# A change to a kernel

A Trainium2 kernel in Tile. Each change is traced through the code before it is run; then its result is given, and at the end why.

## The inputs

From the reference program:

~~~python
kernel_name = 'mk_gnn_preln_d4_gnn_r8_f90d67'
~~~

The reference program's inputs, by name, type and shape:

~~~text
x: float32 [6250, 128]
src: int32 [100000]
dst: int32 [100000]
edge_type_32: int32 [100000]
edge_weight1: float32 [100000, 1]
L0_gnn_W_fuse: float32 [128, 256]
L0_gnn_b_fuse: float32 [128]
L0_gnn_W_in: float32 [128, 128]
L0_gnn_b_in: float32 [128]
L0_gnn_complex_weight: float32 [65, 2]
L0_gnn_alpha: float32 []
L0_gnn_gamma: float32 [128]
L0_gnn_beta: float32 [128]
L1_gnn_weight: float32 [8, 128, 128]
L1_gnn_w_comp: float32 [32, 8]
L1_gnn_bias_param: float32 [128]
L2_gnn_W_gat: float32 [128, 128]
L2_gnn_att_src: float32 [8, 16]
L2_gnn_att_dst: float32 [8, 16]
L2_gnn_b_gat: float32 [128]
L2_gnn_W1: float32 [128, 512]
L2_gnn_b1: float32 [512]
L2_gnn_W2: float32 [512, 128]
L2_gnn_b2: float32 [128]
L2_gnn_ln1_g: float32 [128]
L2_gnn_ln1_b: float32 [128]
L2_gnn_ln2_g: float32 [128]
L2_gnn_ln2_b: float32 [128]
~~~

## The kernel

This version passes the check below. Parts that the changes do not touch are left out, as marked.

~~~python
from contextlib import ExitStack
import numpy as np
import concourse.bass as bass
import concourse.tile as tile
from concourse import mybir
from concourse._compat import with_exitstack
from concourse.masks import make_identity
F32 = mybir.dt.float32
I32 = mybir.dt.int32
BF16 = mybir.dt.bfloat16
F16 = mybir.dt.float16
AF = mybir.ActivationFunctionType
OP = mybir.AluOpType
AX = mybir.AxisListType
PSUM = bass.MemoryType.PSUM
DVE = mybir.EngineType.DVE
N = 6250
D = 128
E = 100000
P = 125
W = N // P
EC = E // P
CH = 128
NK = (E + W * (CH - 1)) // CH
NS = NK * CH
SF = 8
PAD = 10
R = 32
B = 8
H = 8
C = D // H
FF = 512
FB = FF // D
NF = D // 2 + 1
D0 = D + 8
SW = D + H
K_STEPS = 10
ALPHA = 0.1
EPS = 1e-5
NEG_SLOPE = 0.2
LOADS = 8
FP = 128
FW = 49
FN = FP * FW
GN = 4
GW = FP // GN
NG = FW * GW
GB = (NG + 127) // 128
RL = 16
GMAX = CH - RL + 1
OVR = 6256
EPAD = 512
HG = FW * GN
HB = 8
EP = 125
LL = 782
LP = 128
HALO = 40
LK = LL + HALO
LT = 16
RW = D + 2 * H
ZROW = LP * LK
DUMMY = LP * LL + HALO
BROWS = LP * (LL + 2)
BIG = 1e30
F32R = mybir.dt.float32r
F8 = mybir.dt.float8e4
# ... lines 68 to 79 stand in the diff
def general(ctx: ExitStack, tc: tile.TileContext, a: dict, out: bass.AP, ident):
    nc = tc.nc
    TT, TS, STT = nc.vector.tensor_tensor, nc.vector.tensor_scalar, nc.vector.scalar_tensor_tensor
    const = ctx.enter_context(tc.tile_pool(name="gconst", bufs=1))
    dram = ctx.enter_context(tc.tile_pool(name="gdram", bufs=1, space=bass.MemoryType.DRAM))
    def row_bcast(src, n, parts=P):
        t = const.tile([parts, n], F32, name=f"row_{src.tensor.name}")
        nc.scalar.dma_start(t, bass.AP(tensor=src.tensor, offset=src.offset, ap=[[0, parts], [1, n]]))
        return t
    def column(src, n, blocks=1):
        t = const.tile([n, blocks], F32, name=f"col_{src.tensor.name}")
        nc.scalar.dma_start(t, bass.AP(tensor=src.tensor, offset=src.offset, ap=[[1, n], [n, blocks]]))
        return t
    def nodes(table):
        return table.rearrange("(w p) d -> p w d", p=P)
    def layer_norm(pool, dst, src):
        m = pool.tile([P, W], F32, name="ln_m")
        v = pool.tile([P, W], F32, name="ln_v")
        sq = pool.tile([P, W, D], F32, name="ln_sq")
        nc.vector.tensor_reduce(m, src, AX.X, OP.add)
        TS(m, m, 1.0 / D, None, op0=OP.mult)
        TT(dst, src, m[:, :, None].to_broadcast([P, W, D]), OP.subtract)
        nc.scalar.activation(sq, dst, AF.Square)
        nc.vector.tensor_reduce(v, sq, AX.X, OP.add)
        nc.scalar.activation(v, v, AF.Sqrt, bias=eps[:P], scale=1.0 / D)
        nc.vector.reciprocal(v, v)
        TT(dst, dst, v[:, :, None].to_broadcast([P, W, D]), OP.mult)
    def ln_relu(pool, dst, src):
        layer_norm(pool, dst, src)
        TS(dst, dst, 0.0, None, op0=OP.max)
    def bc_row(row):
        return row[:, None, :].to_broadcast([P, W, row.shape[-1]])
    def leaky(dst, z):
        STT(dst, z, NEG_SLOPE, z, op0=OP.mult, op1=OP.max)
    class Windows:
        def __getitem__(self, k):
            if k % LOADS == 0:
                _, self.values = nc.values_load_multi_w_load_instructions(
                    chunk_win[0:1, k:min(k + LOADS, NK)], engines=[DVE], min_val=0, max_val=W - 1,
                    skip_runtime_bounds_check_because="it counts at most W - 1 window ends")
            return self.values[k % LOADS]
    def gather(tile_, table, idx, k):
        nc.gpsimd.indirect_dma_start(
            out=tile_, out_offset=None, in_=table,
            in_offset=bass.IndirectOffsetOnAxis(ap=idx[:, k:k + 1], axis=0))
    def one_hot(pool, k, weight=None):
        s = pool.tile([CH, P], F32, name="one_hot")
        if weight is None:
            TS(s, node_iota, dst_loc[:, k:k + 1], None, op0=OP.is_equal)
        else:
            TS(s, node_iota, dst_loc[:, k:k + 1], weight[:, k:k + 1], op0=OP.is_equal, op1=OP.mult)
        return s
    def put_at(acc, win, part, op=OP.add):
        at = acc[:, bass.ds(win, 1), :].rearrange("p o d -> p (o d)")
        TT(at, at, part, op)
    def aggregate(acc, table, idx, width, weight=None, tag=""):
        wins = Windows()
        with tc.tile_pool(name=f"rows{tag}", bufs=12) as rp, tc.tile_pool(name=f"hot{tag}", bufs=6) as hp, \
                tc.tile_pool(name=f"agg_ps{tag}", bufs=6, space=PSUM) as ap:
            for k in range(NK):
                win = wins[k]
                rows = rp.tile([CH, width], F32, name="rows")
                gather(rows, table, idx, k)
                ps = ap.tile([P, width], F32, name="part")
                nc.tensor.matmul(ps, one_hot(hp, k, weight), rows, start=True, stop=True)
                put_at(acc, win, ps)
    def transpose_windows(pp, sp, src, w0, n, name):
        ps = pp.tile([D, n, P], F32, name=f"{name}_ps")
        for i in range(n):
            nc.tensor.transpose(ps[:, i, :], src[:, w0 + i, :], ident[:P, :P])
        t = sp.tile([D, n * P], F32, name=name)
        nc.scalar.copy(t, ps.rearrange("d n p -> d (n p)"))
        return t
    blocks = [(w, min(4, W - w)) for w in range(0, W, 4)]
    x = const.tile([P, W, D], F32, name="x")
    eps = const.tile([128, 1], F32, name="eps")
    nc.vector.memset(eps, EPS)
    node_iota = const.tile([CH, P], F32, name="node_iota")
    nc.gpsimd.iota(node_iota, pattern=[[1, P]], base=0, channel_multiplier=0,
                   allow_small_or_imprecise_dtypes=True)
    dst_loc = const.tile([CH, NK], F32, name="dst_loc")
    norm = const.tile([CH, NK], F32, name="norm")
    src_idx = const.tile([CH, NK], I32, name="src_idx")
    rel_idx = const.tile([CH, NK], I32, name="rel_idx")
    dst_idx = const.tile([CH, NK], I32, name="dst_idx")
    chunk_win = const.tile([1, NK], I32, name="chunk_win")
    chunk_end = const.tile([128, W], F32, name="chunk_end")
    dinv = const.tile([P, W], F32, name="dinv")
    slots = dram.tile([NS, SF], F32, name="slots")
# ... lines 169 to 182 left out
    with tc.tile_pool(name="sort", bufs=1) as sp, tc.tile_pool(name="sort2", bufs=2) as sp2, \
# ... lines 184 to 187 left out
        for key in ("dst", "src", "edge_type_32"):
            raw = sp2.tile([P, EC], I32, name="raw")
            nc.sync.dma_start(raw, a[key].rearrange("(p c) -> p c", c=EC))
            if key == "dst":
                nc.vector.tensor_copy(dst_f, raw)
                nc.vector.tensor_copy(pay[:, :, 1], dst_f)
            elif key == "src":
# ... lines 195 to 200 left out
        nc.sync.dma_start(x, nodes(a["x"]))
# ... lines 202 to 208 left out
        TS(win, dst_f, float(P), None, op0=OP.is_ge)
# ... lines 210 to 224 left out
        before = sp.tile([P, P], F32, name="before")
        nc.gpsimd.memset(before, 1.0)
        nc.gpsimd.affine_select(before, before, pattern=[[1, P]], compare_op=OP.is_gt, fill=0.0,
                                base=0, channel_multiplier=-1)
        row_base = pp.tile([P, W], F32, name="row_base")
        nc.tensor.matmul(row_base, before, total, start=True, stop=True)
        count = pp.tile([128, W], F32, name="count")
        nc.tensor.matmul(count, ones[:, :128], total, start=True, stop=True)
        n_chunk_i = sp.tile([128, W], I32, name="n_chunk_i")
        TS(n_chunk_i, count, float(CH - 1), None, op0=OP.add)
        TS(n_chunk_i, n_chunk_i, 7, None, op0=OP.arith_shift_right)
# ... lines 236 to 241 left out
        TT(base, chunk_end[:P], n_chunk[:P], OP.subtract)
# ... lines 243 to 248 left out
        pos_i = sp.tile([P, EC], I32, name="pos_i")
        nc.vector.tensor_copy(pos_i, pos)
        lane = sp.tile([P, EC], I32, name="lane")
        TS(lane, pos_i, CH - 1, None, op0=OP.bitwise_and)
        TS(pos_i, pos_i, 7, None, op0=OP.arith_shift_right)
        row_i = sp.tile([P, EC], I32, name="row_i")
# ... lines 255 to 261 left out
        with tc.tile_pool(name="prep", bufs=1) as qp, tc.tile_pool(name="prep_ps", bufs=1, space=PSUM) as pq:
            ln_relu(qp, h[:, :, :D], x)
            nc.vector.memset(h[:, :, D:], 1.0)
            nc.sync.dma_start(nodes(table0), h)
# ... lines 266 to 325 left out
    with tc.tile_pool(name="l0b", bufs=1) as bp, tc.tile_pool(name="l0w", bufs=2) as wp:
# ... lines 327 to 330 left out
        TS(dinv, cnt, 1.0, None, op0=OP.add)
# ... lines 332 to 334 left out
        TS(rc, cnt, 1.0, None, op0=OP.max)
# ... lines 336 to 338 left out
        with tc.tile_pool(name="l0ps", bufs=2, space=PSUM) as pp:
# ... lines 340 to 360 left out
            TT(sh, beta, sh, OP.subtract)
# ... lines 362 to 368 left out
    with tc.tile_pool(name="l1", bufs=1) as bp:
        acc = bp.tile([P, W, D], F32, name="acc1")
        with tc.tile_pool(name="l1h", bufs=1) as l1h, tc.tile_pool(name="l1w", bufs=2) as wp, \
# ... lines 372 to 391 left out
        aggregate(acc, table1, rel_idx, D, weight=norm, tag="1")
# ... lines 393 to 396 left out
    with tc.tile_pool(name="l2", bufs=1) as lp:
# ... lines 398 to 404 left out
        rows2 = {key: row_bcast(a[f"L2_gnn_{key}"], D)
                 for key in ("att_src", "att_dst", "b_gat", "b2", "ln1_g", "ln1_b", "ln2_g", "ln2_b")}
        with tc.tile_pool(name="l2a", bufs=1) as l2a:
# ... lines 408 to 413 left out
            with tc.tile_pool(name="l2h", bufs=1) as l2h, tc.tile_pool(name="l2w", bufs=2) as wp, \
# ... lines 415 to 428 left out
                nc.sync.dma_start(nodes(table2), hw)
# ... lines 430 to 441 left out
                nc.sync.dma_start(nodes(table2s), mx)
            wins = Windows()
            with tc.tile_pool(name="mrows", bufs=12) as rp, tc.tile_pool(name="mhot", bufs=6) as hp, \
                    tc.tile_pool(name="mdiag", bufs=3) as dp, tc.tile_pool(name="mps", bufs=3, space=PSUM) as ap:
                for k in range(NK):
                    win = wins[k]
                    rows = rp.tile([CH, H], F32, name="mrow")
                    gather(rows, table2s, src_idx, k)
# ... lines 450 to 460 left out
            TS(mx, mx, shift_c, None, op0=OP.subtract)
# ... lines 462 to 464 left out
            nc.sync.dma_start(nodes(table2d), dm)
            TT(mx, a_s, a_d, OP.add)
            leaky(a_d, mx)
            TT(a_d, a_d, dm[:, :, H:], OP.subtract)
# ... lines 469 to 473 left out
        with tc.tile_pool(name="grows", bufs=12) as rp, tc.tile_pool(name="ghot", bufs=6) as hp, \
                tc.tile_pool(name="gsm", bufs=6) as sp, tc.tile_pool(name="gps", bufs=6, space=PSUM) as ap:
            for k in range(NK):
# ... lines 477 to 479 left out
                gather(ends, table2d, dst_idx, k)
                gather(rows, table2, src_idx, k)
# ... lines 482 to 484 left out
                TT(z, z, ends[:, H:], OP.subtract)
# ... lines 486 to 494 left out
        with tc.tile_pool(name="l2f", bufs=1) as fp, tc.tile_pool(name="l2fw", bufs=2) as wp, \
# ... lines 496 to 524 left out
    with tc.tile_pool(name="l3", bufs=1) as lp:
# ... lines 526 to 533 left out
        nc.sync.dma_start(nodes(table3), acc)
        TS(h, h, ALPHA, None, op0=OP.mult)
        with tc.For_i(0, K_STEPS, 1):
            aggregate(acc, table3, src_idx, D, tag="3")
            for w0 in range(0, W, 10):
# ... lines 539 to 542 left out
                nc.sync.dma_start(nodes(table3)[:, ws], acc[:, ws])
        STT(x.rearrange("p w d -> p (w d)"), xk.rearrange("p w d -> p (w d)"), 0.0,
            x.rearrange("p w d -> p (w d)"), op0=OP.max, op1=OP.add)
        nc.sync.dma_start(nodes(out), x)
# ... lines 547 to 551 left out
        for at, stage in reversed(list(enumerate(stages))):
            if 0 <= turn - at < n:
                stage(turn - at)
def _fast(ctx, tc, a, out, pre):
    nc = tc.nc
    TT, TS, STT = nc.vector.tensor_tensor, nc.vector.tensor_scalar, nc.vector.scalar_tensor_tensor
    ident, eps, deg = pre["ident"], pre["eps"], pre["deg"]
    P, W = FP, FW
    const = ctx.enter_context(tc.tile_pool(name="fconst", bufs=1))
    dram = ctx.enter_context(tc.tile_pool(name="fdram", bufs=1, space=bass.MemoryType.DRAM))
# ... lines 562 to 571 left out
    def nodes(table):
        return table.rearrange("(w p) d -> p w d", p=P)
# ... lines 574 to 598 left out
    def gather(tile_, table, idx, k):
        nc.gpsimd.indirect_dma_start(
            out=tile_, out_offset=None, in_=table,
            in_offset=bass.IndirectOffsetOnAxis(ap=idx[:, k:k + 1], axis=0))
# ... lines 603 to 613 left out
    end_row = const.tile([P, W], I32, name="end_row")
    begin_row = const.tile([P, W], I32, name="begin_row")
    src_e = const.tile([LP, LE], I32, name="src_e")
    same_e = const.tile([LP, LE], F32, name="same_e")
    end_e = const.tile([P, TW], I32, name="end_e")
    carry_e = const.tile([P, TW], I32, name="carry_e")
# ... lines 620 to 624 left out
    x_kept = dram.tile([FN, D], F32, name="x_kept")
    z_at = [dram.tile([FN, D], F32, name=f"z_at{i}") for i in range(2)]
    z_first = dram.tile([FN, D], F32, name="z_first")
    scan3 = dram.tile([LP * LE + 1, D], F32, name="scan3")
    carry3 = dram.tile([LP + 1, D], F32, name="carry3")
    adj = dram.tile([DW, P, W * P], F8, name="adj")
# ... lines 631 to 636 left out
    TS(dinv, deg, 1.0, None, op0=OP.add)
    nc.scalar.activation(dinv, dinv, AF.Sqrt)
    nc.vector.reciprocal(dinv, dinv)
    TS(rc, deg, 1.0, None, op0=OP.max)
# ... lines 641 to 643 left out
    src_l = late.tile([LP, LK], I32, name="lane_src")
    norm_l = late.tile([LP, LK], F32, name="lane_norm")
    rel_l = late.tile([LP, LK], I32, name="rel_l")
    same = late.tile([LP, LK], F32, name="same")
    NT = (LK + LT - 1) // LT
    cut = late.tile([LP, NT, LT + 1], F32, name="cut")
    reach = {step: late.tile([LP, LK], F32, name=f"reach{step}") for step in (1, 2, 4, 8)}
# ... lines 651 to 670 left out
    nc.sync.dma_start(x[:, :full, :], nodes(a["x"][0:full * P, :]))
    nc.sync.dma_start(x[:tail, full, :], a["x"][full * P:N, :])
    with tc.tile_pool(name="csr_k", bufs=1) as sp, tc.tile_pool(name="csr_kps", bufs=2, space=PSUM) as pp2:
# ... lines 674 to 678 left out
        row_i = sp.tile([128, GB], I32, name="p_row")
        nc.vector.tensor_copy(row_i, gstart)
        TS(row_i, row_i, 4, None, op0=OP.arith_shift_right)
        got = sp.tile([128, GB, CH], I32, name="p_got")
        for b in range(GB):
            nc.gpsimd.indirect_dma_start(
                out=got[:, b, :], out_offset=None, in_=overlap,
# ... lines 686 to 689 left out
        flat = got.rearrange("p b c -> p (b c)")
        cols = [128, GB, CH]
        t_i = sp.tile(cols, I32, name="p_ti")
        loc = sp.tile(cols, F32, name="p_loc")
        ok = sp.tile(cols, F32, name="p_ok")
        key = sp.tile(cols, F32, name="p_key")
        fl = lambda t: t.rearrange("p b c -> p (b c)")
        TS(fl(t_i), flat, 13, None, op0=OP.arith_shift_right)
        TT(loc, t_i, first[:, :, None].to_broadcast(cols), OP.subtract)
        TS(fl(ok), fl(loc), 0.0, None, op0=OP.is_ge)
        STT(fl(ok), fl(loc), float(GN), fl(ok), op0=OP.is_lt, op1=OP.mult)
        TS(fl(t_i), flat, 8191, None, op0=OP.bitwise_and)
        TS(fl(t_i), fl(t_i), 7, None, op0=OP.arith_shift_right)
        STT(fl(key), fl(t_i), float(GN), fl(loc), op0=OP.mult, op1=OP.add)
        STT(fl(key), fl(key), 1.0, fl(ok), op0=OP.add, op1=OP.mult)
        TS(fl(key), fl(key), -1.0, None, op0=OP.add)
        TS(fl(t_i), flat, FP - 1, None, op0=OP.bitwise_and)
        nc.vector.tensor_copy(fl(loc), fl(t_i))
        for b0 in range(0, GB, 4):
            n = min(4, GB - b0)
            for t, to in ((key, key_v), (loc, key_s)):
# ... lines 711 to 732 left out
        TS(cw, cw, dft_s, None, op0=OP.mult)
# ... lines 734 to 757 left out
    def chores(sp):
        dst_l = sp.tile([LP, LK], I32, name="lane_dst")
        typ_l = sp.tile([LP, LK], I32, name="lane_typ")
        for t, line, fill in ((dst_l, a["dst"], -1), (src_l, a["src"], 0), (typ_l, a["edge_type_32"], 0),
                              (norm_l, a["edge_weight1"], 0.0)):
# ... lines 763 to 769 left out
        nc.scalar.dma_start(scan3[LP * LE:, :], zero[0:1, :D])
        nc.scalar.dma_start(carry3[0:1, :], zero[0:1, :D])
        dst_e = sp.tile([LP, LE], I32, name="dst_e")
        nc.sync.dma_start(dst_e, a["dst"][E0:].rearrange("(p k) -> p k", k=LE))
        nc.sync.dma_start(src_e, a["src"][E0:].rearrange("(p k) -> p k", k=LE))
# ... lines 775 to 789 left out
        for step, t in reach.items():
            TT(t[:, :LK - step], dst_l[:, step:], dst_l[:, :LK - step], OP.is_equal)
            yield
            TS(t[:, :LK - step], t[:, :LK - step], BIG, -BIG, op0=OP.mult, op1=OP.add)
        has = sp.tile([P, W], F32, name="has")
        TS(has, deg, 0.5, None, op0=OP.is_gt)
        row = sp.tile([P, W], F32, name="row")
        TT(row, pre["ends"], deg, OP.subtract)
        TS(row, row, float(HALO - DUMMY), None, op0=OP.add)
        TT(row, row, has, OP.mult)
        TS(begin_row, row, float(DUMMY), None, op0=OP.add)
# ... lines 801 to 807 left out
        for w0 in range(0, W, 7):
# ... lines 809 to 816 left out
        TS(end_row, row, float(ZROW), None, op0=OP.add)
        yield
        nc.vector.memset(same_e[:, 0:1], 0.0)
        TT(same_e[:, 1:], dst_e[:, 1:], dst_e[:, :LE - 1], OP.is_equal)
        edge = sp.tile([P, LP - 1], F32, name="edge")
        nc.gpsimd.iota(edge, pattern=[[LE, LP - 1]], base=LE, channel_multiplier=0,
                       allow_small_or_imprecise_dtypes=True)
        at = {}
        for key in ("last", "first"):
            t = sp.tile([P, TW], F32, name=f"{key}_e")
            if key == "last":
                TS(t, pre["ends"][:, DW:], -1.0 - E0, None, op0=OP.add)
            else:
                TT(t, pre["ends"][:, DW:], deg[:, DW:], OP.subtract)
                TS(t, t, -float(E0), None, op0=OP.add)
            lane = sp.tile([P, TW], F32, name=f"lane_{key}")
            for w0 in range(0, TW, 5):
                n = min(5, TW - w0)
# ... lines 835 to 838 left out
            at[key] = t, lane
            yield
        t = at["last"][0]
        TS(t, t, -float(LP * LE), None, op0=OP.add)
        TT(t, t, has[:, DW:], OP.mult)
        TS(end_e, t, float(LP * LE), None, op0=OP.add)
        t = at["first"][1]
        TT(t, at["last"][1], t, OP.is_gt)
        TT(carry_e, t, at["last"][1], OP.mult)
# ... lines 848 to 854 left out
    with tc.tile_pool(name="bxs", bufs=1) as bx, tc.tile_pool(name="bps", bufs=2, space=PSUM) as bps, \
# ... lines 856 to 865 left out
        def parted(b):
# ... lines 867 to 871 left out
            TT(r1, h, to[:, :, 0, :], OP.subtract)
            nc.scalar.copy(to[:, :, 1, :], r1)
            TT(to[:, :, 2, :], r1, to[:, :, 1, :], OP.subtract)
# ... lines 875 to 909 left out
        behind = None
        for w in range(W + 1):
            if w < W:
                stag = bst.tile([P, W, P], F8, name="stag")
            if behind is not None:
                ps_d = dps.tile([P, 3 * D], F32, name="dense0")
            for q in range(GW // 4):
# ... lines 917 to 933 left out
                if behind is not None:
                    per = (W + GW // 4 - 1) // (GW // 4)
                    dense(ps_d, behind, range(q * per, min(W, (q + 1) * per)))
                if q % 4 == 3:
                    next(between, None)
            if behind is not None:
                finish(w - 1, ps_d)
            if w < W:
                if w < DW:
                    looped = bst.tile([P, P], F8, name="looped")
                    TT(looped, stag[:, w, :], eye, OP.add, saturate=False)
                    nc.sync.dma_start(adj[w], stag.rearrange("p s d -> p (s d)"))
                    nc.sync.dma_start(adj[w][:, w * P:(w + 1) * P], looped)
                behind = stag
# ... lines 948 to 964 left out
        TT(sh, beta, sh, OP.subtract)
    early.close()
    with tc.tile_pool(name="fl1w", bufs=2) as wp, tc.tile_pool(name="fl1hr", bufs=3) as hp, \
# ... lines 968 to 999 left out
    with tc.tile_pool(name="fl1r", bufs=4) as rp:
        before = None
        for k0 in range(0, LK, LT):
            n = min(LT, LK - k0)
            rows = rp.tile([LP, LT, D], F32, name="rows1")
            for t in range(n):
                k = k0 + t
                gather(rows[:, t, :], table1, rel_l, k)
# ... lines 1008 to 1014 left out
    l2p = l2.enter_context(tc.tile_pool(name="fl2", bufs=1, side="right"))
    hw = l2p.tile([P, W, SW], F32, name="hw")
    a_d = l2p.tile([P, W, H], F32, name="a_d")
    own = l2p.tile([P, W, H], F32, name="own")
# ... lines 1019 to 1025 left out
    for i, key in enumerate(("ln1_g", "ln1_b")):
        nc.scalar.dma_start(ln1[:, i:i + 1], a[f"L2_gnn_{key}"].rearrange("(p o) -> p o", o=1))
    rows2 = {key: row_bcast(a[f"L2_gnn_{key}"], D, pool=l2p)
             for key in ("att_src", "att_dst", "b_gat", "ln2_g", "ln2_b")}
    wg = l2p.tile([D, SW + H], F32, name="wg")
    nc.sync.dma_start(wg[:, :D], a["L2_gnn_W_gat"])
    with tc.tile_pool(name="fl2w", bufs=2) as wp, tc.tile_pool(name="fl2ps", bufs=2, space=PSUM) as pp:
# ... lines 1033 to 1037 left out
        got, ht2 = {}, {}
        def take1(b):
            w0, n = blocks[b]
            got[b] = wp.tile([P, 4, D], F32, name="got1", bufs=4)
            for i in range(n):
                gather(got[b][:, i, :], scan1, end_row, w0 + i)
        def end1(b):
            w0, n = blocks[b]
            g = got[b][:, :n, :]
# ... lines 1047 to 1055 left out
        def rows_2(b):
# ... lines 1057 to 1062 left out
            nc.sync.dma_start(nodes(table2)[:, w0:w0 + n, :], hw[:, w0:w0 + n, :])
# ... lines 1064 to 1072 left out
    with tc.tile_pool(name="fl2d", bufs=1) as l2d, tc.tile_pool(name="fl2r", bufs=4) as rp, \
# ... lines 1074 to 1079 left out
        before = up = None
        for k0 in range(0, LK, LT):
# ... lines 1082 to 1084 left out
            for t in range(n):
                gather(rows[:, t, :SW], table2, src_l, k0 + t)
# ... lines 1087 to 1105 left out
            step = 1
            while step < n:
                far = sp.tile([LP, LT, H], F32, name="far2")
                TT(far[:, :n - step], top[:, step:], reach[step][:, k0:k0 + n - step, None].to_broadcast(
                    [LP, n - step, H]), OP.add)
                TT(top[:, :n - step], top[:, :n - step], far[:, :n - step], OP.max)
                step *= 2
            z = sp.tile([LP, LT, H], F32, name="z2")[:, :n, :]
            TT(z, zt[:, :, 1:n + 1].rearrange("p h t -> p t h"), top, OP.subtract)
# ... lines 1115 to 1119 left out
            if k0:
                less = sp.tile([LP, H], F32, name="less2")
                TS(less, top_before[:, :, LT], cut[:, k0 // LT, 1:2], None, op0=OP.add)
                TT(less, less, top[:, 0, :], OP.subtract)
# ... lines 1124 to 1135 left out
        TT(own, hw[:, :, D:], a_d, OP.add)
        leaky(own, own)
# ... lines 1138 to 1142 left out
    with tc.tile_pool(name="fl2f", bufs=2) as fp, tc.tile_pool(name="fl2fps", bufs=1, space=PSUM) as pp, \
            tc.tile_pool(name="fl2fps2", bufs=2, space=PSUM) as pp2:
        got, fac, h1, ht3, ffs, us, z0 = ({} for _ in range(7))
        shape4 = lambda n: [P, n, H, C]
        def take2(b):
            w0, n = blocks[b]
            got[b] = fp.tile([P, 4, RW], F32, name="got2", bufs=3)
            for i in range(n):
                gather(got[b][:, i, :], scan2, end_row, w0 + i)
        def weigh(b):
            w0, n = blocks[b]
            g, o = got[b][:, :n, :], own[:, w0:w0 + n, :]
            f = fac[b] = fp.tile([P, 2, 4, H], F32, name="fac")[:, :, :n, :]
            top = fp.tile([P, 4, H], F32, name="top")[:, :n, :]
            TT(top, o, g[:, :, SW:], OP.max)
            TT(f[:, 0], g[:, :, SW:], top, OP.subtract)
            TT(f[:, 1], o, top, OP.subtract)
            nc.scalar.activation(f, f, AF.Exp)
            TT(top, g[:, :, D:SW], f[:, 0], OP.mult)
            TT(top, top, f[:, 1], OP.add)
            nc.vector.reciprocal(top, top)
            TT(f, f, top[:, None, :, :].to_broadcast([P, 2, n, H]), OP.mult)
        def attend(b):
            w0, n = blocks[b]
            f = fac[b]
            u = us[b] = fp.tile([P, 4, D], F32, name="u")[:, :n, :]
            v = fp.tile([P, 4, D], F32, name="v")[:, :n, :]
            for dst, src, i in ((u, got[b][:, :n, :D], 0), (v, hw[:, w0:w0 + n, :D], 1)):
                TT(dst.rearrange("p w (h c) -> p w h c", h=H), src.rearrange("p w (h c) -> p w h c", h=H),
                   f[:, i, :, :, None].to_broadcast(shape4(n)), OP.mult)
            TT(u, u, v, OP.add)
            TT(u, u, by_node[:, w0:w0 + n, :], OP.add)
        def norm3(b):
            n = blocks[b][1]
            h1[b] = fp.tile([P, 4, D], F32, name="h1g")[:, :n, :]
            layer_norm(fp, h1[b], us[b], n)
        def inner(b):
            n = blocks[b][1]
            ps = pp.tile([D, 4, P], F32, name="ht3_ps")
            for i in range(n):
                nc.tensor.transpose(ps[:, i, :], h1[b][:, i, :], ident)
            ht = ht3[b] = fp.tile([D, 4 * P], F32, name="ht3")
            nc.scalar.activation(ht[:, :n * P], ps[:, :n, :].rearrange("d n p -> d (n p)"), AF.Identity,
                                 bias=ln1[:, 1:2], scale=ln1[:, 0:1])
            ff = ffs[b] = fp.tile([D, FB, 4 * P], F32, name="ff")
            for f in range(FB):
                ps = pp2.tile([D, 4 * P], F32, name="ff_ps")
                nc.tensor.matmul(ps[:, :n * P], w1[:, f * D:(f + 1) * D], ht[:, :n * P], start=True, stop=True)
                nc.scalar.activation(ff[:, f, :n * P], ps[:, :n * P], AF.Relu, bias=b1[:, f:f + 1])
        def outer(b):
            n = blocks[b][1]
            po = pp2.tile([D, 4 * P], F32, name="fo_ps")
            for f in range(FB):
                nc.tensor.matmul(po[:, :n * P], w2[:, f, :], ffs[b][:, f, :n * P], start=(f == 0), stop=(f == FB - 1))
            ut = fp.tile([D, 4 * P], F32, name="u2t")
            STT(ut[:, :n * P], po[:, :n * P], b2, ht3[b][:, :n * P], op0=OP.add, op1=OP.add)
            us[b] = pp2.tile([P, 4, D], F32, name="u2_ps")[:, :n, :]
            for i in range(n):
                nc.tensor.transpose(us[b][:, i, :], ut[:, i * P:(i + 1) * P], ident)
        def norm4(b):
            w0, n = blocks[b]
            t = fp.tile([P, 4, D], F32, name="n4")[:, :n, :]
            layer_norm(fp, t, us[b], n)
            TT(t, t, bc_row(rows2["ln2_g"], n), OP.mult)
            xb = x[:, w0:w0 + n, :]
            TT(xb, xb, t, OP.add)
            nc.sync.dma_start(nodes(x_kept)[:, w0:w0 + n, :], xb)
        def norm5(b):
            w0, n = blocks[b]
            z0[b] = fp.tile([P, 4, D], F32, name="z0")[:, :n, :]
            layer_norm(fp, z0[b], x[:, w0:w0 + n, :], n, relu=True, scale=dinv[:, w0:w0 + n])
        def part5(b):
            w0, n = blocks[b]
            t = fp.tile([P, 4, D], F32, name="z_hi")[:, :n, :]
            TS(t.bitcast(I32), z0[b].bitcast(I32), -4096, None, op0=OP.bitwise_and)
            nc.scalar.copy(parts[0][:, w0:w0 + n, 0, :], t)
            TT(parts[0][:, w0:w0 + n, 1, :], z0[b], t, OP.subtract)
            nc.sync.dma_start(nodes(z_at[0])[:, w0:w0 + n, :], z0[b])
            t = fp.tile([P, 4, D], F32, name="z_al")[:, :n, :]
            TS(t, z0[b], ALPHA, None, op0=OP.mult)
            nc.sync.dma_start(nodes(z_first)[:, w0:w0 + n, :], t)
        in_turn(NB, take2, weigh, attend, norm3, inner, outer, norm4, norm5, part5)
    l2.close()
    mid.close()
    right.close()
    d9 = const.tile([P, W], F32, name="d9")
    back = const.tile([P, W], F32, name="back3")
    TT(d9, dinv, dinv, OP.mult)
    TS(d9, d9, 1.0 - ALPHA, None, op0=OP.mult)
# ... lines 1232 to 1261 stand in the diff
                    nc.scalar.activation(at["z"][:, i, :], at["z"][:, i, :], AF.Relu,
                                         scale=back[:, w0 + i:w0 + i + 1])
            else:
# ... lines 1265 to 1271 stand in the diff
            m = min(n, full - w0)
# ... lines 1273 to 1295 stand in the diff
        if n % 3 == 2:
            nc.vector.tensor_copy(ar, frm)
        else:
            nc.scalar.copy(ar, frm)
    def product(key, i0, i1):
        step, g, c = key
        if c == 0 and i0 == 0:
            sums[g] = pp.tile([D, GD * P], F32, name="dense3")
        for i in range(i0, i1):
            s = c * GS + i
            for part in range(2):
                nc.tensor.matmul(sums[g], parts[step % 2][:, s, part, :], casts[key][:, i].rearrange("p w c -> p (w c)"),
                                 start=(s == 0 and part == 0), stop=(s == W - 1 and part == 1))
    def evict(g, at):
        at["y"] = yp.tile([D, GD * P], F32, name="y3")
        nc.scalar.copy(at["y"], sums[g])
    def turn_back(at):
        at["sums"] = pt.tile([P, GD, D], F32, name="yt3")
        for i in range(GD):
            nc.tensor.transpose(at["sums"][:, i, :], at["y"][:, i * P:(i + 1) * P], ident)
    def collect(step, k, tiles):
        tiles[k] = rp.tile([LP, LC, D], F32, name="rows3")
        for t in range(LC):
            gather(tiles[k][:, t, :], z_at[step % 2], src_e, k * LC + t)
    def run_on(k, tiles):
        for t in range(LC):
            col = k * LC + t
            if col:
# ... lines 1324 to 1349 stand in the diff
            if c == 6:
                state = {}
# ... lines 1352 to 1369 stand in the diff
    last.close()
@with_exitstack
def gnn4_kernel(ctx: ExitStack, tc: tile.TileContext, a: dict, out: bass.AP):
    nc = tc.nc
    TT, TS, STT = nc.vector.tensor_tensor, nc.vector.tensor_scalar, nc.vector.scalar_tensor_tensor
    const = ctx.enter_context(tc.tile_pool(name="pre", bufs=1))
    dram = ctx.enter_context(tc.tile_pool(name="pre_dram", bufs=1, space=bass.MemoryType.DRAM))
    ident = const.tile([128, 128], F32, name="ident_p")
    make_identity(nc, ident)
    eps = const.tile([128, 1], F32, name="eps_p")
    nc.vector.memset(eps, EPS)
    deg = const.tile([FP, FW], F32, name="deg")
    ends = const.tile([FP, FW], F32, name="ends")
    iota_s = const.tile([CH, FP, 2], BF16, name="iota_s")
    nc.gpsimd.iota(iota_s, pattern=[[1, FP], [0, 2]], base=0, channel_multiplier=0,
                   allow_small_or_imprecise_dtypes=True)
    flag = const.tile([1, 1], I32, name="flag")
    redo = const.tile([1, 1], I32, name="redo")
    packed = dram.tile([E + EPAD], I32, name="packed")
    overlap = dram.tile([OVR, CH], I32, name="overlap")
    starts = dram.tile([NG], F32, name="starts")
    with tc.tile_pool(name="csr", bufs=1) as sp, tc.tile_pool(name="csr2", bufs=4) as sp2, \
            tc.tile_pool(name="csr_ps", bufs=1, space=PSUM) as pp, \
            tc.tile_pool(name="csr_ps2", bufs=2, space=PSUM) as pp2:
        dst_i = sp.tile([EP, EC], I32, name="p_dst")
        src_i = sp.tile([EP, EC], I32, name="p_src")
        next_i = sp.tile([EP, EC], I32, name="p_next")
        line = a["dst"]
        nc.sync.dma_start(dst_i, line.rearrange("(p c) -> p c", c=EC))
        nc.scalar.dma_start(src_i, a["src"].rearrange("(p c) -> p c", c=EC))
        nc.vector.memset(next_i, N)
        nc.sync.dma_start(next_i[:EP - 1], line[1:1 + (EP - 1) * EC].rearrange("(p c) -> p c", c=EC))
        nc.sync.dma_start(next_i[EP - 1:EP, :EC - 1], line[1 + (EP - 1) * EC:E].rearrange("(o c) -> o c", o=1))
        pk = sp.tile([EP, EC], I32, name="p_pk")
        TS(pk, dst_i, 13, None, op0=OP.logical_shift_left)
        TT(pk, pk, src_i, OP.bitwise_or)
        nc.sync.dma_start(packed[0:E].rearrange("(p c) -> p c", c=EC), pk)
        rest = sp.tile([16, EPAD // 16], I32, name="p_rest")
        nc.vector.memset(rest, 8191 << 13)
        nc.scalar.dma_start(packed[E:E + EPAD].rearrange("(p c) -> p c", p=16), rest)
        nc.scalar.dma_start(overlap, bass.AP(tensor=packed.tensor, offset=packed.offset, ap=[[RL, OVR], [1, CH]]))
        fall = sp.tile([EP, EC], F32, name="p_fall")
        TT(fall, dst_i, next_i, OP.is_gt)
        bad = sp.tile([EP, 1], F32, name="p_bad")
        nc.vector.tensor_reduce(bad, fall, AX.X, OP.max)
        part_i = sp.tile([EP, EC], I32, name="p_part")
        hi = sp.tile([EP, EC], BF16, name="p_hi")
        lo = sp.tile([EP, EC], BF16, name="p_lo")
        TS(part_i, dst_i, 7, None, op0=OP.arith_shift_right)
        nc.vector.tensor_copy(hi, part_i)
        TS(part_i, dst_i, FP - 1, None, op0=OP.bitwise_and)
        nc.vector.tensor_copy(lo, part_i)
        cnt_ps = pp.tile([FW, FP], F32, name="hist_ps")
        for c0 in range(0, EC, 16):
            oh = sp2.tile([EP, 8, 64, 2], BF16, name="hist_h")
            ol = sp2.tile([EP, 8, FP, 2], BF16, name="hist_l")
            for hot, keys in ((oh, hi), (ol, lo)):
                shape = list(hot.shape)
                k = keys[:, c0:c0 + 16].rearrange("p (a b) -> p a b", b=2)
                TT(hot, k[:, :, None, :].to_broadcast(shape), iota_s[:EP, None, :shape[2], :].to_broadcast(shape),
                   OP.is_equal)
            for c in range(16):
                nc.tensor.matmul(cnt_ps, oh[:, c // 2, :FW, c % 2], ol[:, c // 2, :, c % 2],
                                 start=(c0 + c == 0), stop=(c0 + c == EC - 1))
        cnt = sp.tile([FW, FP], F32, name="p_cnt")
        nc.vector.tensor_copy(cnt, cnt_ps)
        deg_ps = pp2.tile([FP, FW], F32, name="p_ps")
        nc.tensor.transpose(deg_ps, cnt, ident[:FW, :FW])
        nc.vector.tensor_copy(deg, deg_ps)
        ones = sp.tile([FW, FP], F32, name="p_ones")
        nc.vector.memset(ones, 1.0)
        run = sp.tile([FW, FP], F32, name="p_run")
        nc.vector.tensor_tensor_scan(run, ones, cnt, 0.0, op0=OP.mult, op1=OP.add)
        before = sp.tile([FW, FW], F32, name="p_before")
        nc.gpsimd.memset(before, 1.0)
        nc.gpsimd.affine_select(before, before, pattern=[[1, FW]], compare_op=OP.is_gt, fill=0.0,
                                base=0, channel_multiplier=-1)
        base_ps = pp2.tile([FW, 1], F32, name="p_ps")
        nc.tensor.matmul(base_ps, before, run[:, FP - 1:FP], start=True, stop=True)
        base = sp.tile([FW, 1], F32, name="p_base")
        nc.vector.tensor_copy(base, base_ps)
        end = sp.tile([FW, FP], F32, name="p_end")
        TS(end, run, base, None, op0=OP.add)
# ... lines 1453 to 1460 left out
        TS(gs, gs, base, None, op0=OP.add)
# ... lines 1462 to 1470 left out
        nc.gpsimd.affine_select(least, least, pattern=[[0, 1]], compare_op=OP.is_ge, fill=-1.0,
                                base=-DW, channel_multiplier=1)
# ... lines 1473 to 1483 left out
        TS(flag, worst, 0.5, None, op0=OP.is_lt)
        TS(redo, worst, 0.5, None, op0=OP.is_ge)
# ... lines 1486 to 1510 left out
def build(arrays_in):
# ... lines 1512 to 1515 left out
    for name, v in [*((n, arrays_in[n]) for n in _INS), ("dft", dft), ("dft_scale", scale)]:
        v = np.ascontiguousarray(v)
        arrays[f"in_{name}_dram"] = v
        args[name] = nc.dram_tensor(f"in_{name}_dram", v.shape, mybir.dt.from_np(v.dtype), kind="ExternalInput").ap()
    (shape, dtype), = _OUTS
    out = nc.dram_tensor("out_0_dram", shape, mybir.dt.from_np(np.dtype(dtype)), kind="ExternalOutput").ap()
# ... lines 1522 to 1529 left out
~~~

## The check

Each version is built for the chip and then run in the instruction-level simulator with its race detector on. The run must end, and the outputs must be finite and agree with the reference within bounds. A version can fail by a data race, a semaphore race, a deadlock, NaN or inf, wrong values, a read of memory that it has not written, or a refusal by the build. The simulator fills memory that was never written with NaN and refuses most reads of bytes that still belong to an earlier tile. Tile gives a tile its slot at its first write; tiles of one tag take their slots in the order in which the code first writes them, while other ready work may be reordered; a deadlock over slots is found when the kernel is built.

## Change 1, to the kernel above

~~~diff
--- before.py
+++ after.py
@@ -68,12 +68,11 @@
 MULTI = 15
 GD = 4
 GS = 7
-GL = 14
-DW = 40
+DW = 44
 TW = FW - DW
-LE = 145
+LE = 84
 E0 = E - LP * LE
-LC = 5
+LC = 6
 ENGINES = (mybir.EngineType.PE, mybir.EngineType.DVE, mybir.EngineType.Activation, mybir.EngineType.Pool,
            mybir.EngineType.SP)
 @with_exitstack
@@ -1232,30 +1231,39 @@
     nc.vector.reciprocal(back, dinv)
     parts.append(last.enter_context(tc.tile_pool(name="fl3x1", bufs=1)).tile([P, W, 2, D], F32R, name="xr1"))
     ap, cp, yp, sp, rp, ep = (last.enter_context(tc.tile_pool(name=f"fl3{k}", bufs=n))
-                              for k, n in (("a", 3), ("c", 3), ("y", 2), ("s", 2), ("r", 5), ("e", 2)))
+                              for k, n in (("a", 6), ("c", 3), ("y", 2), ("s", 2), ("r", 5), ("e", 1)))
     pp = last.enter_context(tc.tile_pool(name="fl3ps", bufs=3, space=PSUM))
     pt = last.enter_context(tc.tile_pool(name="fl3pt", bufs=2, space=PSUM))
     plan = []
     def then(time, do, *args):
         plan.append((time, len(plan), do, args))
+    def slot(time):
+        return 3 * -int(-time // 3) + 0.01
     def rows_behind(time, step, w0, n, at):
-        out_at, kind = step == K_STEPS - 1, "t" if n == 3 else ""
-        pool, wide = (ep, 3) if n == 3 else (sp, GD)
+        out_at, kind = step == K_STEPS - 1, "t" if n == TW else ""
+        pool, wide = (ep, TW) if kind else (sp, GD)
         z_to, new = z_at[(step + 1) % 2], parts[(step + 1) % 2][:, w0:w0 + n]
         def fetch():
             at["first"] = pool.tile([P, wide, D], F32, name=f"first3{kind}")
             nc.sync.dma_start(at["first"], nodes(z_first)[:, w0:w0 + n, :])
+            if out_at and not kind:
+                at["t"] = pool.tile([P, wide, D], F32, name="split_t")
+                nc.sync.dma_start(at["t"], nodes(x_kept)[:, w0:w0 + n, :])
         def scale():
             z = at["z"] = at["more"] if kind else pool.tile([P, wide, D], F32, name="z3")
             for i in range(n):
                 STT(z[:, i, :], at["sums"][:, i, :], d9[:, w0 + i:w0 + i + 1], at["first"][:, i, :],
                     op0=OP.mult, op1=OP.add)
-            t = at["t"] = at["own"] if kind else pool.tile([P, wide, D], F32, name="split_t")
+            if kind:
+                at["t"] = at["own"]
+                if out_at:
+                    nc.sync.dma_start(at["t"], nodes(x_kept)[:, w0:w0 + n, :])
             if out_at:
-                nc.sync.dma_start(t, nodes(x_kept)[:, w0:w0 + n, :])
                 return
-            TS(t.bitcast(I32), z.bitcast(I32), -4096, None, op0=OP.bitwise_and)
-            TT(new[:, :, 1, :], z, t, OP.subtract)
+            if not kind:
+                at["t"] = pool.tile([P, wide, D], F32, name="split_t")
+            TS(at["t"].bitcast(I32), z.bitcast(I32), -4096, None, op0=OP.bitwise_and)
+            TT(new[:, :, 1, :], z, at["t"], OP.subtract)
         def keep():
             if out_at:
                 for i in range(n):
@@ -1265,7 +1273,7 @@
                 nc.scalar.copy(new[:, :, 0, :], at["t"])
         def store():
             if not out_at:
-                nc.sync.dma_start(nodes(z_to)[:, w0:w0 + n, :], at["z"])
+                nc.gpsimd.dma_start(nodes(z_to)[:, w0:w0 + n, :], at["z"])
                 return
             xb = at["t"]
             TT(xb, xb, at["z"], OP.add)
@@ -1273,23 +1281,19 @@
             nc.sync.dma_start(nodes(out[0:full * P, :])[:, w0:w0 + m, :], xb[:, :m, :])
             if m < n:
                 nc.sync.dma_start(out[full * P:N, :], xb[:tail, m, :])
-        then(time - 3, fetch)
+        then(time - 6, fetch)
+        time = slot(time)
         then(time, scale)
-        then(time + 0.6, keep)
-        then(time + (1.2 if out_at else 0.5), store)
+        then(time + 2.3, keep)
+        then(slot(time + 2.4) if out_at else time + 2.7, store)
     order = [(g, c) for c0, c1 in ((0, 5), (5, 7)) for g in (0, 1) for c in range(c0, c1)]
     order += [(g, c) for g in range(2, DW // GD) for c in range(7)]
     NP = len(order)
     loads, casts, sums = {}, {}, {}
     def load(key):
         step, g, c = key
-        s0 = c * GS
-        wide = GS if c == 4 else 2 * GS
-        am = ap.tile([P, GD, 2 * GS * P], F8, name="am")
-        nc.sync.dma_start(am[:, :, :wide * P],
-                          adj[g * GD:(g + 1) * GD, :, s0 * P:(s0 + wide) * P].rearrange("w p c -> p w c"))
-        for i in range(wide // GS):
-            loads[step, g, c + i] = am[:, :, i * GS * P:(i + 1) * GS * P]
+        am = loads[key] = ap.tile([P, GD, GS * P], F8, name="am")
+        nc.sync.dma_start(am, adj[g * GD:(g + 1) * GD, :, c * GS * P:(c + 1) * GS * P].rearrange("w p c -> p w c"))
     def cast(key, n):
         ar = casts[key] = cp.tile([P, GS, GD, P], F32R, name="ar")
         frm = loads.pop(key).rearrange("p w (s c) -> p s w c", c=P)
@@ -1324,26 +1328,25 @@
                 prev = tiles[k][:, t - 1, :] if t else tiles[k - 1][:, LC - 1, :]
                 STT(tiles[k][:, t, :], prev, same_e[:, col:col + 1], tiles[k][:, t, :], op0=OP.mult, op1=OP.add)
     def put_down(k, tiles):
-        nc.sync.dma_start(scan3[0:LP * LE].rearrange("(p k) d -> p k d", k=LE)[:, k * LC:(k + 1) * LC, :], tiles[k])
         if (k + 1) * LC == LE:
-            nc.sync.dma_start(carry3[1:LP + 1, :], tiles[k][:, LC - 1, :])
-    def fetch_ends(w0, at):
-        at["got"], at["more"] = (ep.tile([P, 3, D], F32, name=f"{k}3") for k in ("got", "more"))
-        for i in range(3):
-            gather(at["got"][:, i, :], scan3, end_e, w0 - DW + i)
-            gather(at["more"][:, i, :], carry3, carry_e, w0 - DW + i)
-    def fetch_own(step, w0, at):
-        at["own"] = ep.tile([P, 3, D], F32, name="own3")
-        nc.sync.dma_start(at["own"], nodes(z_at[step % 2])[:, w0:w0 + 3, :])
+            nc.gpsimd.dma_start(carry3[1:LP + 1, :], tiles[k][:, LC - 1, :])
+        nc.gpsimd.dma_start(scan3[0:LP * LE].rearrange("(p k) d -> p k d", k=LE)[:, k * LC:(k + 1) * LC, :], tiles[k])
+    def fetch_ends(step, at):
+        at["got"], at["more"], at["own"] = (ep.tile([P, TW, D], F32, name=f"{k}3") for k in ("got", "more", "own"))
+        nc.sync.dma_start(at["own"], nodes(z_at[step % 2])[:, DW:, :])
+        for i in range(TW):
+            gather(at["more"][:, i, :], carry3, carry_e, i)
+        for i in range(TW):
+            gather(at["got"][:, i, :], scan3, end_e, i)
     def add_up(at):
+        TT(at["more"], at["own"], at["more"], OP.add)
         TT(at["got"], at["got"], at["more"], OP.add)
-        TT(at["got"], at["got"], at["own"], OP.add)
         at["sums"] = at["got"]
+    pace, behind = 2.9, 6.2
     for step in range(K_STEPS):
         for at, (g, c) in enumerate(order):
             n, key = step * NP + at, (step, g, c)
-            if c in (0, 2, 4, 5):
-                then(n - 4.8, load, key)
+            then(n - 6.3, load, key)
             then(n - 2, cast, key, n)
             then(n, product, key, 0, 3)
             then(n + 0.45, product, key, 3, GS)
@@ -1352,18 +1355,17 @@
                 then(n + 1, evict, g, state)
                 then(n + 1.4, turn_back, state)
                 rows_behind(n + 1.75, step, g * GD, GD, state)
-        tiles, n = {}, step * NP
+        tiles, n = {}, step * NP + behind
         for k in range(LE // LC):
-            there = n + 1.91 * k + 6.5
-            then(max(there - 8, n + 1.3), collect, step, k, tiles)
+            there = n + pace * (k + 1)
+            then(there - pace, collect, step, k, tiles)
+            there = slot(there + 3)
             then(there, run_on, k, tiles)
-            then(there + 0.8, put_down, k, tiles)
-        for j in range(TW // 3):
-            state, w0, there = {}, DW + 3 * j, n + 65.2 + 2.3 * j
-            then(there - 3.2, fetch_ends, w0, state)
-            then(there - 2.5, fetch_own, step, w0, state)
-            then(there, add_up, state)
-            rows_behind(there + 0.05, step, w0, 3, state)
+            then(max(there + 2, n + pace * (k + 4) - 0.1), put_down, k, tiles)
+        state, there = {}, n + pace * (LE // LC + 3) + 0.5
+        then(there, fetch_ends, step, state)
+        then(slot(there + 5), add_up, state)
+        rows_behind(slot(there + 5), step, DW, TW, state)
     with tc.manual_schedule():
         for _, _, do, args in sorted(plan, key=lambda p: p[:2]):
             do(*args)
~~~

### Trace

1. The hunks, in order.
 - Constants: `GL` goes; `DW` 40→44, so `TW` 9→5; `LE` 145→84; `LC` 5→6. These touch `adj`, `src_e`, `same_e`, `end_e`, `carry_e`, `scan3` and the tail windows.
 - Pools: `a` 3→6 slots, `e` 2→1. `slot(time)` is new. `rows_behind` puts scale and the final store on multiples of 3, fetches 6 units early, and on the last step fetches `x_kept` into `split_t` at fetch time.
 - `store` moves to `nc.gpsimd` for the inner steps.
 - `load` moves one chunk per tile.
 - `put_down`, `fetch_ends` and `add_up` become one tail of 5 windows, with gpsimd DMAs.
 - The plan has new times: `pace` 2.9, `behind` 6.2.

2. Shapes. `DW // GD` = 11 groups, so `order` has 14 + 9·7 = 77 entries. `LE // LC` = 14 with no remainder, so `(k + 1) * LC == LE` is met at k = 13. `E0` = 100000 − 128·84 = 89248. Windows 44 to 48 hold 618 of 6250 nodes, near 9900 edges if edges are spread evenly, against room for 10752. The loop `range(0, TW, 5)` runs once with n = 5. In the tail's final store, `full` is 48 (6250 = 48·128 + 106), so m = min(5, 4) = 4 and window 48 goes out through `xb[:tail, m, :]`. These close.

3. Space per partition. `am`: 3·7168 = 6·3584 = 21504, unchanged. `rows3`: 12800→15360. The `e` pool: 2·4·1536 = 12288→4·2560 = 10240. Net +512. `src_e` and `same_e` lose 488 and the two index tables lose 32, so there is about no growth before padding.

4. `am` and `ar`. Is a slot wanted before its last reader? Load of chunk n is at n − 6.3; chunk n − 6 is cast at n − 8, earlier. Cast n is at n − 2, and the last product of n − 3 is at n − 2.55. Both close.

5. PSUM. `sums` has 3 slots: groups 0, 1, 2, 3 start at 0, 5, 14, 21, and group 0 is evicted at 12. `yt3` has 2 slots: turn_back at 12.4, 14.4, 21.4; scales of groups 0 and 1 are both at 15.01. Group 2 comes after both. Close.

6. Sparse rows, with base n = 77·step + 6.2. Collect k is at n + 2.9k. Tile k − 5 is read by `run_on(k-4)`, at latest about n + 2.9(k − 3) + 6.01, before collect k. Its `put_down` is at the later of n + 2.9(k − 1) − 0.1 and at most n + 2.9(k − 4) + 8.01, both before n + 2.9k. This matters since both are now on gpsimd. `fetch_ends`, at n + 49.8, follows the last `put_down` at n + 49.2. Close.

7. Does a step read `z_at` before the prior step's stores are written? Group 10 ends at 77s − 1 for next step s. Its scale is at slot(77s + 0.75): 78.01, 156.01, 234.01 for s = 1, 2, 3, which is at most 77s + 3.01. Its store is at most 77s + 5.71, and collect starts at 77s + 6.2. The order holds. Next-step products on windows 40 to 43 come at 77s + 10, after the keep at 77s + 5.31 at latest. The tail's keep for step 0 is at 68.31, before its product at 88. Close.

8. Tail pool `e`, one slot. Step 0: ends 56, add_up 63.01, first 57.01, scale 66.01, store 68.71. The next `fetch_ends` is at 133. On the last step the `x_kept` DMA into `own3` follows `add_up`, which read it. Close. The new gpsimd DMAs are plain F32 to F32 between SBUF and DRAM, with no cast and no PSUM side.

9. `first3`, 2 slots. Group 2 fetches at n0 + 4.75, where n0 is group 0's last chunk; group 0's scale is at n0 + 2.01, 3.01 or 4.01 by phase. It is always earlier. Close.

10. `split_t`, 2 slots. On inner steps it is written in `scale` and last read in `keep`, with groups far enough apart: group 2's scale is no earlier than n0 + 10.75, after group 0's keep. On the last step its first write moves to `fetch`: `at["t"] = pool.tile([P, wide, D], F32, name="split_t")`, then `nc.sync.dma_start(at["t"], nodes(x_kept)...)`. Step 9 starts at 693.
 - Group 0: n = 704, time 705.75, fetch 699.75, scale slot(705.75) = 708.01, keep 710.31, store slot(710.41) = 711.01.
 - Group 1: n = 706, fetch 701.75, scale 708.01, store 711.01.
 - Group 2: n = 713, time 714.75, fetch 708.75.

 The previous holders, groups 9 and 10 of step 8, are done: group 10 scales at 696.01 and keeps at 698.31. Groups 0 and 1 of step 9 therefore take both slots, and group 2 needs group 0's slot at 708.75.

11. Who frees that slot? Group 0's last access is in `store` at 711.01: `TT(xb, xb, at["z"], OP.add)` and then `nc.sync.dma_start(nodes(out[0:full * P, :])...xb...)`. That DMA is on the sync queue, and so is group 2's `x_kept` DMA, written 2.26 units earlier. In program order on sync, group 2's DMA waits for the slot, and the DMA that frees it stands behind. No other engine can break the circle.

12. Could the wait be harmless, as a late release on another engine would be? The removed collect time, `there - 8`, stood before `run_on(k-4)` at −7.64, but collect was on gpsimd and its reader on vector, so the vector queue could still advance. Here waiter and releaser share a queue. The code sits under `with tc.manual_schedule():`, which by its name keeps the written order; what it does is not printed. If it let ready work pass a blocked DMA, the store could go first and the circle would open.

13. Other last-step groups: group 3 fetches at 715.75, after group 1's store at 711.01. Later groups are 7 apart, so fetch i falls well after store i − 2. Only group 2 has the circle, because groups 0 and 1 end two chunks apart and share one rounded slot.

14. Weighing. Space, DRAM order, the PSUM slots and the tail close. The one fault is `split_t` with 2 slots on the last step: a third tile wanted at 708.75 while the first is held until a sync DMA at 711.01 behind it on that queue. It is independent of timing once the written order is kept, and would be met when slots are resolved at build. The forecast is a deadlock, with the doubt resting on whether the manual schedule holds each queue to the written order.

Verdict before the run: it deadlocks (chance of passing: 21 in 100).

### Result

The version deadlocked.

~~~text
DeadlockException: Deadlock detected!
Tile split_t_41702 (needed by I-41703, InstDMACopy from kernel.py::1251) is waiting for a slot of tag 'split_t' (without tag= or offset=, a tile's tag is its name) of pool 'fl3s' (bufs=2); all of that tag's slots are held by split_t_41439, split_t_41479.
If the tiles on a line above must be live at the same time, raise bufs= for their tag or give some of them another tag.
  line 1529, in kernel: nc, arrays = build(inputs)
  line 1524, in build: with tile.TileContext(nc) as tc:
~~~

## Why change 1 failed

Another version passed the same check. Against the failing version:

~~~diff
--- before.py
+++ after.py
@@ -1246,22 +1246,17 @@
         def fetch():
             at["first"] = pool.tile([P, wide, D], F32, name=f"first3{kind}")
             nc.sync.dma_start(at["first"], nodes(z_first)[:, w0:w0 + n, :])
-            if out_at and not kind:
-                at["t"] = pool.tile([P, wide, D], F32, name="split_t")
-                nc.sync.dma_start(at["t"], nodes(x_kept)[:, w0:w0 + n, :])
+        def fetch_kept():
+            at["t"] = at["own"] if kind else pool.tile([P, wide, D], F32, name="split_t")
+            nc.sync.dma_start(at["t"], nodes(x_kept)[:, w0:w0 + n, :])
         def scale():
             z = at["z"] = at["more"] if kind else pool.tile([P, wide, D], F32, name="z3")
             for i in range(n):
                 STT(z[:, i, :], at["sums"][:, i, :], d9[:, w0 + i:w0 + i + 1], at["first"][:, i, :],
                     op0=OP.mult, op1=OP.add)
-            if kind:
-                at["t"] = at["own"]
-                if out_at:
-                    nc.sync.dma_start(at["t"], nodes(x_kept)[:, w0:w0 + n, :])
             if out_at:
                 return
-            if not kind:
-                at["t"] = pool.tile([P, wide, D], F32, name="split_t")
+            at["t"] = at["own"] if kind else pool.tile([P, wide, D], F32, name="split_t")
             TS(at["t"].bitcast(I32), z.bitcast(I32), -4096, None, op0=OP.bitwise_and)
             TT(new[:, :, 1, :], z, at["t"], OP.subtract)
         def keep():
@@ -1282,6 +1277,8 @@
             if m < n:
                 nc.sync.dma_start(out[full * P:N, :], xb[:tail, m, :])
         then(time - 6, fetch)
+        if out_at:
+            then(time + 0.1 if kind else time - 1, fetch_kept)
         time = slot(time)
         then(time, scale)
         then(time + 2.3, keep)
~~~

On the last step (`out_at`) `fetch` now first-writes `split_t`, at `time - 6`; `fl3s` has two slots for that tag. Step 9 starts at 693. Groups 0 and 1 fetch at 699.75 and 701.75 and take both slots. Each releases its slot only after the output DMA in `store`, and both stores round to `slot(time + 2.4)` = 711.01. Group 2 ends at chunk 713, so its fetch falls at 708.75, earlier in the written order. Its `x_kept` DMA waits on `nc.sync` for a slot that is freed behind it, by output DMAs on the same queue. The message names two holders and an `InstDMACopy` as waiter, but no groups; groups 0, 1 and 2 are the likely ones.

The rule: a tile takes its slot at its first write, and under `tc.manual_schedule()` a first write placed ahead of its slot's release on the same queue cannot be passed by that release. The message and the plan's times fit this; what `manual_schedule` does is not printed. The kernel before the change passed with `collect` written ahead of a release on another engine.

In the kernel before the change, a step had 70 chunks and `split_t` was first written in `scale`: on the last step, which starts at 630, group 0 stored at 643.95 and group 2 scaled at 651.75.

The repair moves that write to `fetch_kept` at `time - 1`: 713.75, after 711.01. That cures the order, with the slots unchanged; the tail's `fetch_kept`, at `time + 0.1`, still follows `add_up`.

On a chip. The build stops while the instructions are being ordered, so no program exists and nothing reaches a chip.

The trace in hindsight. Steps 10 and 11 decided it: the third `split_t` is wanted at 708.75, while both slots are held until 711.01 by DMAs on the same sync queue. Step 12 left open whether `manual_schedule` keeps the written order; the deadlock fits that it does, and no pass of ready work opened the circle. Step 13 holds for the later groups: group 4 fetches at 722.75, after group 2's store at 720.01. Step 2 took `full` = 48 and `tail` = 106 from the node count, since their definitions are left out. The other closed places, such as the sparse tiles, `yt3` and the single-slot tail pool, stand unaltered in the passing version, except that the tail's `x_kept` DMA moves from `scale` to `fetch_kept`. No second fault was named.

To carry over. When a change in a manually ordered plan moves a tile's first write earlier and rounds its release to a later shared time, list first-write and last-access times per slot. Check the closest pair of holders against the next request, above all where the waiter and the release share a queue.
